# Widening the one-hot matmul path from a few edge groups to 57/64/64, with an 11-row tile window and padded 1104-column one-hot tiles

A Trainium2 kernel in raw Bass, reviewed for correctness before it was run.

## The reference

~~~python
import numpy as np
import jax
import jax.numpy as jnp
def _softmax(x, axis=-1):
    return jax.nn.softmax(x, axis=axis)
def _gelu(x):
    return jax.nn.gelu(x, approximate=True)
def _silu(x):
    return jax.nn.silu(x)
def _sigmoid(x):
    return jax.nn.sigmoid(x)
def _layernorm(x, axis=-1, eps=1e-05):
    m = jnp.mean(x, axis=axis, keepdims=True)
    v = jnp.var(x, axis=axis, keepdims=True)
    return (x - m) / jnp.sqrt(v + eps)
def _scatter_add(tgt, idx, src, axis=0):
    return tgt.at[idx].add(src)
def _segment_sum(src, seg, n):
    return jax.ops.segment_sum(src, seg, n)
kernel_name = 'mk_gnn_preln_d2_gnn_r8_8cc54d'
def setup_inputs(seed: int=0):
    np.random.seed(seed)
    _w = jnp.asarray
    def _rec_inputs():
        import jax
        import jax.numpy as jnp
        _gk = jax.random.key(seed)
        x = -0.000202 + 1 * jax.random.normal(jax.random.fold_in(_gk, 1), (12500, 64), jnp.float32)
        _s = jax.random.randint(jax.random.fold_in(_gk, 2), (100000,), 0, 12500, jnp.int32)
        _d = jax.random.randint(jax.random.fold_in(_gk, 3), (100000,), 0, 12500, jnp.int32)
        _loop = jnp.arange(12500, dtype=jnp.int32)
        src = jnp.concatenate([_s, _d, _loop])
        dst = jnp.concatenate([_d, _s, _loop])
        _o = jnp.argsort(dst, stable=True)
        src = src[_o]
        dst = dst[_o]
        edge_attr_64 = -8.16379e-05 + 0.999858 * jax.random.normal(jax.random.fold_in(_gk, 12), (212500, 64), jnp.float32)
        return (x, src, dst, edge_attr_64)
    x, src, dst, edge_attr_64 = _rec_inputs()
    def _L0_gnn_setup():
        import jax, jax.numpy as jnp
        import numpy as np
        N_NODES = 12500
        N_EDGES = 200000
        EMB = 64
        BN_EPS = 1e-05
        key = jax.random.key(seed)
        ks = jax.random.split(key, 8)
        node_feats = jax.random.normal(ks[0], (N_NODES, EMB), dtype=jnp.float32)
        edge_feats = jax.random.normal(ks[1], (N_EDGES, EMB), dtype=jnp.float32)
        src = jax.random.randint(ks[2], (N_EDGES,), 0, N_NODES, dtype=jnp.int32)
        dst = jax.random.randint(ks[3], (N_EDGES,), 0, N_NODES, dtype=jnp.int32)
        lim1 = 1.0 / np.sqrt(EMB)
        lim2 = 1.0 / np.sqrt(2 * EMB)
        W1 = jax.random.uniform(ks[4], (EMB, 2 * EMB), minval=-lim1, maxval=lim1, dtype=jnp.float32)
        b1 = jax.random.uniform(ks[5], (2 * EMB,), minval=-lim1, maxval=lim1, dtype=jnp.float32)
        W2 = jax.random.uniform(ks[6], (2 * EMB, EMB), minval=-lim2, maxval=lim2, dtype=jnp.float32)
        b2 = jax.random.uniform(ks[7], (EMB,), minval=-lim2, maxval=lim2, dtype=jnp.float32)
        bn_gamma = jnp.ones((EMB,), dtype=jnp.float32)
        bn_beta = jnp.zeros((EMB,), dtype=jnp.float32)
        return {'node_feats': node_feats, 'edge_feats': edge_feats, 'src': src, 'dst': dst, 'W1': W1, 'b1': b1, 'W2': W2, 'b2': b2, 'bn_gamma': bn_gamma, 'bn_beta': bn_beta}
    _L0_gnn_all = _L0_gnn_setup()
    _L0_gnn_in = {k: v for k, v in _L0_gnn_all.items() if k in ('W1', 'b1', 'W2', 'b2', 'bn_gamma', 'bn_beta')}
    del _L0_gnn_all
    def _L1_gnn_setup():
        import jax, jax.numpy as jnp
        import numpy as np
        N = 12500
        E = 200000
        IN_C = 64
        HID_C = 64
        OUT_C = 64
        GW = 0.8
        EPS = 1e-05
        def _gcn_conv(x, W, b, src, dst, enorm, n):
            xw = x @ W
            msg = xw[src] * enorm[:, None]
            out = jax.ops.segment_sum(msg, dst, num_segments=n)
            return out + b
        key = jax.random.key(seed)
        ks = jax.random.split(key, 8)
        node_features = jax.random.normal(ks[0], (N, IN_C), dtype=jnp.float32)
        edges = jax.random.randint(ks[1], (2, E), 0, N, dtype=jnp.int64)
        s1 = 1.0 / np.sqrt(IN_C)
        s2 = 1.0 / np.sqrt(HID_C)
        W1 = jax.random.uniform(ks[2], (IN_C, HID_C), jnp.float32, -s1, s1)
        b1 = jnp.zeros((HID_C,), jnp.float32)
        W2 = jax.random.uniform(ks[3], (HID_C, OUT_C), jnp.float32, -s2, s2)
        b2 = jnp.zeros((OUT_C,), jnp.float32)
        ln_w = jnp.ones((1,), jnp.float32)
        ln_b = jnp.zeros((1,), jnp.float32)
        return {'node_features': node_features, 'edges': edges, 'W1': W1, 'b1': b1, 'W2': W2, 'b2': b2, 'ln_w': ln_w, 'ln_b': ln_b}
    _L1_gnn_all = _L1_gnn_setup()
    _L1_gnn_in = {k: v for k, v in _L1_gnn_all.items() if k in ('W1', 'b1', 'W2', 'b2', 'ln_w', 'ln_b')}
    del _L1_gnn_all
    return {'x': x, 'src': src, 'dst': dst, 'edge_attr_64': edge_attr_64, 'L0_gnn_W1': _L0_gnn_in['W1'], 'L0_gnn_b1': _L0_gnn_in['b1'], 'L0_gnn_W2': _L0_gnn_in['W2'], 'L0_gnn_b2': _L0_gnn_in['b2'], 'L0_gnn_bn_gamma': _L0_gnn_in['bn_gamma'], 'L0_gnn_bn_beta': _L0_gnn_in['bn_beta'], 'L1_gnn_W1': _L1_gnn_in['W1'], 'L1_gnn_b1': _L1_gnn_in['b1'], 'L1_gnn_W2': _L1_gnn_in['W2'], 'L1_gnn_b2': _L1_gnn_in['b2'], 'L1_gnn_ln_w': _L1_gnn_in['ln_w'], 'L1_gnn_ln_b': _L1_gnn_in['ln_b']}
def reference(x, src, dst, edge_attr_64, L0_gnn_W1, L0_gnn_b1, L0_gnn_W2, L0_gnn_b2, L0_gnn_bn_gamma, L0_gnn_bn_beta, L1_gnn_W1, L1_gnn_b1, L1_gnn_W2, L1_gnn_b2, L1_gnn_ln_w, L1_gnn_ln_b):
    import jax
    import jax.numpy as jnp
    def _L0_gnn_ref(node_feats, edge_feats, src, dst, W1, b1, W2, b2, bn_gamma, bn_beta):
        import jax, jax.numpy as jnp
        import numpy as np
        N_NODES = 12500
        N_EDGES = 200000
        EMB = 64
        BN_EPS = 1e-05
        n_nodes = node_feats.shape[0]
        msg = node_feats[src] + edge_feats
        agg = jax.ops.segment_sum(msg, dst, num_segments=n_nodes)
        h = jax.nn.relu(agg @ W1 + b1) @ W2 + b2
        mean = jnp.mean(h, axis=0)
        var = jnp.mean(jnp.square(h - mean), axis=0)
        h = (h - mean) * jax.lax.rsqrt(var + BN_EPS) * bn_gamma + bn_beta
        return h
    def _L1_gnn_ref(node_features, edges, W1, b1, W2, b2, ln_w, ln_b):
        import jax, jax.numpy as jnp
        import numpy as np
        N = 12500
        E = 200000
        IN_C = 64
        HID_C = 64
        OUT_C = 64
        GW = 0.8
        EPS = 1e-05
        def _gcn_conv(x, W, b, src, dst, enorm, n):
            xw = x @ W
            msg = xw[src] * enorm[:, None]
            out = jax.ops.segment_sum(msg, dst, num_segments=n)
            return out + b
        n = node_features.shape[0]
        loops = jnp.arange(n, dtype=edges.dtype)
        src = jnp.concatenate([edges[0], loops])
        dst = jnp.concatenate([edges[1], loops])
        deg = jax.ops.segment_sum(jnp.ones_like(dst, dtype=node_features.dtype), dst, num_segments=n)
        dis = jnp.where(deg > 0, jax.lax.rsqrt(deg), 0.0)
        enorm = dis[src] * dis[dst]
        h = jax.nn.relu(_gcn_conv(node_features, W1, b1, src, dst, enorm, n))
        x = GW * h + (1.0 - GW) * h
        x = jax.nn.relu(_gcn_conv(x, W2, b2, src, dst, enorm, n))
        mean = jnp.mean(x)
        var = jnp.mean((x - mean) ** 2)
        x = (x - mean) * jax.lax.rsqrt(var + EPS) * ln_w + ln_b
        return x
    edge_index = jnp.stack([src, dst])
    h = jnp.maximum(_layernorm(x, axis=-1), 0.0)
    x = x + _L0_gnn_ref(h, edge_attr_64, src, dst, L0_gnn_W1, L0_gnn_b1, L0_gnn_W2, L0_gnn_b2, L0_gnn_bn_gamma, L0_gnn_bn_beta)
    h = jnp.maximum(_layernorm(x, axis=-1), 0.0)
    x = x + _L1_gnn_ref(h, edge_index, L1_gnn_W1, L1_gnn_b1, L1_gnn_W2, L1_gnn_b2, L1_gnn_ln_w, L1_gnn_ln_b)
    return x
_drawn_inputs = setup_inputs
def setup_inputs(seed=0):
    import zlib
    import numpy as np
    out = dict(_drawn_inputs(seed))
    spreads = {'L0_gnn_bn_gamma': (1.0, 0.2),
     'L0_gnn_bn_beta': (0.0, 0.1),
     'L1_gnn_b1': (0.0, 0.1),
     'L1_gnn_b2': (0.0, 0.1)}
    factors = {'L0_gnn_b1': 6.486, 'L0_gnn_b2': 8.0}
    for name, (base, spread) in spreads.items():
        noise = np.random.default_rng([zlib.crc32(name.encode()), seed]).standard_normal(out[name].shape)
        drawn = base * np.exp(spread * noise) if base else spread * noise
        out[name] = jnp.asarray(drawn.astype(out[name].dtype))
    for name, factor in factors.items():
        out[name] = (out[name] * factor).astype(out[name].dtype)
    return out
~~~

## The kernel before

This version passed the check below.

Parts that the change does not touch are left out, as marked.

~~~python
from contextlib import ExitStack
import concourse.bass as bass
from concourse import mybir
ALU = mybir.AluOpType
ACT = mybir.ActivationFunctionType
F32 = mybir.dt.float32
I32 = mybir.dt.int32
F16 = mybir.dt.float16
BF16 = mybir.dt.bfloat16
X = mybir.AxisListType.X
ds = bass.ds
P = 128
F = 64
HID = 128
PN = 125
W = 128
NT = 10
VR = 12
NSLOT = 4
NEDGE = 4
NS = 2
NOH = 3
LAG = 11
DENSE = (4, 5, 5)
EPS = 1e-05
MAGIC = 12582912.0
GW = 0.8
class Sem:
    def __init__(self, handle):
        self.h = handle
        self.n = 0
    def inc(self, ins, by=1):
        ins.then_inc(self.h, by)
        self.n += by
        return (self.h, self.n)
def kernel_body(nc, x, src, dst, edge, W01, b01, W02, b02, gamma, beta,
                          W11, b11, W12, b12, ln_w, ln_b, out):
    N = x.shape[0]
    E = src.shape[0]
    J = N // PN
    G = E // (P * NT)
    R = (E - G * P * NT) // 2
    assert N == J * PN and 1 < R <= P and E == G * P * NT + 2 * R
    NG = G + 1
    JF = J * F
    dense = [min(d, G) for d in DENSE]
    DM = max(dense)
    DG = min(dense)
    DT = DM * NT
    VJ = VR * J
    KC = 4 * J
    assert KC <= 512 and VR == 12 and NT * VR <= P and VJ <= 2048
    pe, act, dve, pool, sp = nc.tensor, nc.scalar, nc.vector, nc.gpsimd, nc.sync
    def wait(eng, *points):
        for h, n in points:
            eng.wait_ge(h, n)
    with ExitStack() as ctx:
        def sb(name, shape, dt=F32):
            return ctx.enter_context(nc.sbuf_tensor(name, shape, dt))
        def sem(name):
            return Sem(ctx.enter_context(nc.semaphore(name)))
        def dram(name, shape):
            return nc.dram_tensor(name, shape, F32, kind="Internal").ap()
        tables = [dram(f"table{k}", [N, F]) for k in range(3)]
        deg_dram = dram("deg_dram", [1, N])
        x1_dram = dram("x1_dram", [N, F])
        o_A = [3 * J * F // 2, 3 * J * F // 2 + P * J // 2]
        o_oh = o_A[1] + P * J // 2
        o_ob = o_oh + NOH * VJ // 2
        o_g = o_ob + NT * PN
        o_e = o_g + NSLOT * NT * F
        o_S = o_e + NEDGE * NT * (F + 1)
        o_v = o_S + NS * NT * W
        AR = o_v + 2 * (F + W)
        acc = sb("acc", [P, N + W])
        arena = sb("arena", [P, AR])
        X1 = arena[:, 0:JF]
        H = arena[:, o_A[0]:o_A[0] + JF]
        C = arena[:, o_A[1]:o_A[1] + JF]
        mean = arena[:, o_v:o_v + J]
        var = arena[:, o_v + J:o_v + 2 * J]
        pst = arena[:, o_e:o_e + (J + 7) // 8 * F].rearrange("p (c f) -> p c f", f=F)
        assert JF == P * J // 2 and 2 * J <= AR - o_v
        srcT = sb("srcT", [P, NT, G - DG], I32)
        relT = sb("relT", [P, NT, G])
        keyT = sb("keyT", [P, DT])
        hibT = sb("hibT", [P, DT])
        rowT = sb("rowT", [P, DM])
        iota16 = sb("iota16", [P, VJ], F16)
        mt = sb("mt", [P, 4])
        src_l = sb("src_l", [P, 2], I32)
        dst_l = sb("dst_l", [P, 2], I32)
        dstb_l = sb("dstb_l", [P, 1], I32)
        rel_l = sb("rel_l", [P, 5])
        base = sb("base", [1, NG], I32)
        iota_i = sb("iota_i", [P, W], I32)
        iota = sb("iota", [P, W])
        rowid = sb("rowid", [P, 1], I32)
        rowf = sb("rowf", [P, 1])
        ident = sb("ident", [P, P])
        ones = sb("ones", [P, P])
        w01 = sb("w01", [F, HID])
        w02 = sb("w02", [HID, F])
        w11 = sb("w11", [F + 1, F])
        w12 = sb("w12", [F + 1, F])
        w12a = sb("w12a", [F, F])
        w12b = sb("w12b", [F + 1, F])
        b01c = sb("b01c", [HID, 1])
        rows = sb("rows", [P, 3, F])
        lnwb = sb("lnwb", [P, 2])
        dis = sb("dis", [P, J])
        dis2 = sb("dis2", [P, J])
        st = sb("st", [P, 4, F])
        sc = sb("sc", [P, 8])
        epst = sb("epst", [P, 1])
        mm = sb("mm", [P, 16])
        flag = sb("flag", [1, 1], I32)
        g_src = sb("g_src", [P, NT], I32)
        g_dst = sb("g_dst", [P, NT], I32)
        g_cur = sb("g_cur", [P, NT])
        psum = ctx.enter_context(nc.psum_tensor("psum", [P, 8, 512], F32))
        ps_b = [psum[:, 3 * i:3 * i + 3, :] for i in range(2)]
        ps_v = psum[:, 6, 0:3 * F]
        ps_g = psum[:, 7, 0:W]
        ps_t = [psum[:, i, :] for i in range(2)]
        ps_h = [psum[:, 3 + i, :] for i in range(2)]
        ps_s = psum[:, 6, :]
        Xs = arena[:, 0:o_A[0]].bitcast(BF16).rearrange("p (j s f) -> p j s f", s=3, f=F)
        A = [arena[:, o:o + P * J // 2].bitcast(BF16) for o in o_A]
        def part(o, k, n):
            return arena[:, o + k * n:o + (k + 1) * n]
        def oh(k):
            return part(o_oh, k, VJ // 2).bitcast(F16)
        def ob(k):
            return part(o_ob, k, NT * PN // 2).bitcast(F16).rearrange("p (t b) -> p t b", b=PN)
        def gbuf(k):
            return part(o_g, k, NT * F).rearrange("p (t f) -> p t f", f=F)
        def ebuf(k):
            return part(o_e, k, NT * (F + 1)).rearrange("p (t f) -> p t f", f=F + 1)
        def sbuf(k):
            return part(o_S, k, NT * W).rearrange("p (t w) -> p t w", w=W)
        def vbuf(k):
            return part(o_v, k, F + W)
        s_c = sem("s_c")
        s_in = [sem(f"s_in{i}") for i in range(6)]
        s_v = sem("s_v")
        s_a = sem("s_a")
        s_p = sem("s_p")
        s_k = sem("s_k")
        s_tab = sem("s_tab")
        s_deg = sem("s_deg")
        s_out = sem("s_out")
        s_gat = [sem(f"s_gat{i}") for i in range(NSLOT)]
        s_edg = [sem(f"s_edg{i}") for i in range(NEDGE)]
        s_oh = sem("s_oh")
        s_bld = sem("s_bld")
        s_ev = sem("s_ev")
        s_app = sem("s_app")
        s_fld = sem("s_fld")
        s_pre = sem("s_pre")
        s_sq = sem("s_sq")
        s_x1 = sem("s_x1")
        s_S = sem("s_S")
        s_mm = sem("s_mm")
        s_add = sem("s_add")
        s_pass = sem("s_pass")
        t_src = sem("t_src")
        t_dst = sem("t_dst")
        t_edg = sem("t_edg")
        t_gat = sem("t_gat")
        t_gd = sem("t_gd")
        t_cur = sem("t_cur")
        t_S = sem("t_S")
        t_mm = sem("t_mm")
        t_add = sem("t_add")
        t_end = sem("t_end")
        def V(ins):
            p = s_v.inc(ins)
            wait(dve, p)
            return p
        edge_g = edge[0:G * P * NT, :].rearrange("(g p t) f -> g p t f", p=P, t=NT)
        edge_r = edge[G * P * NT:E, :].rearrange("(p t) f -> p t f", t=2)
        src_g = src[0:G * P * NT].rearrange("(g p t) -> g p t", p=P, t=NT)
        dst_g = dst[0:G * P * NT].rearrange("(g p t) -> g p t", p=P, t=NT)
        src_r = src[G * P * NT:E].rearrange("(p t) -> p t", t=2)
        dst_r = dst[G * P * NT:E].rearrange("(p t) -> p t", t=2)
        blocks = [(b, min(P, G - b)) for b in range(0, G, P)]
        NB = len(blocks)
        EG = P * NT
        def raw(k, b, r):
            return acc[0:r, (k * NB + b) * EG:(k * NB + b + 1) * EG]
        tblocks = [(b, min(P, DT - b)) for b in range(0, DT, P)]
        TB = len(tblocks)
        o_raw = 2 * NB * EG
        def raw_t(k, b, r):
            o = o_raw + (k * TB + b) * P
            return acc[0:r, o:o + P]
        assert o_raw + 2 * TB * P <= N + W and o_oh + 2 * NB * EG + 5 * TB * P + P <= o_v
        xv = x.rearrange("(p j) f -> p (j f)", p=PN)
        for k, a in ((0, dst), (1, src)):
            for b, (g0, r) in enumerate(blocks):
                rows_d = a[g0 * EG:(g0 + r) * EG].rearrange("(g e) -> g e", e=EG)
                p_raw = s_in[k].inc(sp.dma_start(raw(k, b, r).bitcast(I32), rows_d), 16)
            for b, (t0, r) in enumerate(tblocks):
                rows_d = a[t0 * P:(t0 + r) * P].rearrange("(g e) -> g e", e=P)
                p_raw = s_in[k].inc(sp.dma_start(raw_t(k, b, r).bitcast(I32), rows_d), 16)
            if k == 0:
                p_dst = p_raw
            else:
                p_src = p_raw
        NCH = 4
        JC = J // NCH if J % NCH == 0 else J
        NCH = J // JC
        p_x = []
        for c in range(NCH):
            s = s_in[2] if c == 0 else sem(f"s_xc{c}")
            p_x.append(s.inc(act.dma_start(X1[0:PN, c * JC * F:(c + 1) * JC * F],
                                           xv[:, c * JC * F:(c + 1) * JC * F]), 16))
        s_in[3].inc(sp.dma_start(base[0:1, 0:G], dst[0:G * EG].rearrange("(g e) -> e g", e=EG)[0:1, :],
                                allow_slow_non_contiguous=True), 16)
        s_in[3].inc(sp.dma_start(base[0:1, G:NG], dst[G * EG:G * EG + 1].rearrange("(a b) -> a b", a=1)), 16)
        s_in[3].inc(sp.dma_start(src_l[0:R, :], src_r), 16)
        s_in[3].inc(sp.dma_start(dst_l[0:R, :], dst_r), 16)
        p_small = s_in[3].inc(sp.dma_start(
            dstb_l[0:R, :], dst[G * EG:G * EG + 1].rearrange("(a b) -> a b", a=1).broadcast_to([R, 1])), 16)
        for t, a in ((w01[:, :], W01), (w02[:, :], W02), (w11[0:F, :], W11), (w12[0:F, :], W12),
                     (w11[F:F + 1, :], b11.rearrange("(a b) -> a b", a=1)),
                     (w12b[F:F + 1, :], b12.rearrange("(a b) -> a b", a=1))):
            s_in[4].inc(sp.dma_start(t, a), 16)
        s_in[4].inc(sp.dma_start(b01c[:, :], b01.rearrange("(a b) -> a b", b=1)), 16)
        for i, a in enumerate((b02, gamma, beta)):
            s_in[4].inc(sp.dma_start(rows[:, i, :], a.rearrange("(a b) -> a b", a=1).broadcast_to([P, F])), 16)
        for i, a in enumerate((ln_w, ln_b)):
            p_w = s_in[4].inc(sp.dma_start(lnwb[:, i:i + 1], a.rearrange("(a b) -> a b", a=1).broadcast_to([P, 1])), 16)
        p_i0 = s_k.inc(pool.iota(iota_i[:, :], pattern=[[1, W]], base=0, channel_multiplier=0))
        p_i1 = s_k.inc(pool.iota(rowid[:, :], pattern=[[0, 1]], base=0, channel_multiplier=1))
        iota_w = C[:, 0:VJ].bitcast(I32)
        p_i1 = s_k.inc(pool.iota(iota_w[:, :], pattern=[[1, VJ]], base=0, channel_multiplier=0))
        wait(dve, p_i1)
        p_i16 = V(dve.tensor_copy(iota16[:, :], iota_w))
        V(dve.tensor_copy(iota[:, :], iota_i[:, :]))
        V(dve.tensor_copy(rowf[:, :], rowid[:, :]))
        p_id = V(dve.tensor_scalar(ident[:, :], iota[:, 0:P], rowf[:, 0:1], None, ALU.is_equal))
        V(dve.memset(epst[:, :], EPS))
        V(dve.memset(mm[:, :], 0.0))
        p_ones = V(dve.memset(ones[:, :], 1.0))
        relf = [part(o_oh, b, EG)[0:r] for b, (g0, r) in enumerate(blocks)]
        srcf = [part(o_oh, NB + b, EG)[0:r] for b, (g0, r) in enumerate(blocks)]
        o_t = o_oh + 2 * NB * EG
        def tile_f(k):
            return part(o_t, k, TB * P)
        rowf_g = part(o_t + 5 * TB * P, 0, P)
        wait(dve, p_dst)
        for b, (g0, r) in enumerate(blocks):
            V(dve.tensor_copy(relf[b], raw(0, b, r).bitcast(I32)))
            V(dve.tensor_copy(mm[0:r, 15:16], relf[b][:, 0:1]))
            V(dve.tensor_scalar(relf[b], relf[b], mm[0:r, 15:16], None, ALU.subtract))
            V(dve.tensor_reduce(mm[0:r, 4 * b:4 * b + 1], relf[b], X, ALU.max))
            V(dve.tensor_reduce(mm[0:r, 4 * b + 1:4 * b + 2], relf[b], X, ALU.min))
        wait(dve, p_src)
        for b, (g0, r) in enumerate(blocks):
            p_raw2 = V(dve.tensor_copy(srcf[b], raw(1, b, r).bitcast(I32)))
        tdst, tsrc, tkey, tb, tq_ = (tile_f(i) for i in range(5))
        V(dve.memset(mt[:, :], 0.0))
        for b, (t0, r) in enumerate(tblocks):
            c0, c1 = b * P, (b + 1) * P
            V(dve.tensor_copy(tdst[0:r, c0:c1], raw_t(0, b, r).bitcast(I32)))
            V(dve.tensor_copy(tsrc[0:r, c0:c1], raw_t(1, b, r).bitcast(I32)))
            V(dve.tensor_copy(mt[0:r, 0:1], tdst[0:r, c0:c0 + 1]))
            V(dve.tensor_scalar(tdst[0:r, c0:c1], tdst[0:r, c0:c1], mt[0:r, 0:1], None, ALU.subtract))
            V(dve.tensor_reduce(mt[0:r, 1:2], tdst[0:r, c0:c1], X, ALU.max))
            V(dve.tensor_reduce(mt[0:r, 2:3], tdst[0:r, c0:c1], X, ALU.min))
            V(dve.tensor_scalar(mt[0:r, 1:2], mt[0:r, 1:2], float(W - VR), None, ALU.add))
            V(dve.tensor_tensor(mm[0:r, 4:5], mm[0:r, 4:5], mt[0:r, 1:2], ALU.max))
            V(dve.tensor_tensor(mm[0:r, 5:6], mm[0:r, 5:6], mt[0:r, 2:3], ALU.min))
            a, q = tsrc[0:r, c0:c1], tq_[0:r, c0:c1]
            V(dve.tensor_scalar(q, a, 1.0 / J, 0.5 / J - 0.5, ALU.mult, ALU.add))
            V(dve.tensor_scalar(q, q, MAGIC, None, ALU.add))
            V(dve.tensor_scalar(tb[0:r, c0:c1], q, MAGIC, None, ALU.subtract))
            V(dve.scalar_tensor_tensor(out=q, in0=tb[0:r, c0:c1], scalar=-float(J), in1=a,
                                       op0=ALU.mult, op1=ALU.add))
            p_tile = V(dve.scalar_tensor_tensor(out=tkey[0:r, c0:c1], in0=tdst[0:r, c0:c1], scalar=float(J),
                                                in1=q, op0=ALU.mult, op1=ALU.add))
        V(dve.memset(rowf_g, 0.0))
        NRB = [(g0, min(r, DM - g0)) for g0, r in blocks if g0 < DM]
        assert len(NRB) == 1
        rD = NRB[0][1]
        p_rows = V(dve.tensor_tensor(
            rowf_g[0:rD, 0:NT * VR].rearrange("p (t r) -> p t r", r=VR),
            relf[0][0:rD, 0:EG:P].rearrange("p (t a) -> p t a", a=1).broadcast_to([rD, NT, VR]),
            iota[0:rD, 0:VR].rearrange("p (a r) -> p a r", a=1).broadcast_to([rD, NT, VR]), ALU.add))
        wait(dve, p_small)
        V(dve.tensor_copy(rel_l[0:R, 0:2], dst_l[0:R, :]))
        V(dve.tensor_copy(rel_l[0:R, 4:5], dstb_l[0:R, :]))
        V(dve.tensor_scalar(rel_l[0:R, 2:4], rel_l[0:R, 0:2], rel_l[0:R, 4:5], None, ALU.subtract))
        V(dve.tensor_copy(mm[0:R, 12:14], rel_l[0:R, 2:4]))
        V(dve.tensor_reduce(mm[:, 14:15], mm[:, 0:14], X, ALU.max))
        V(dve.tensor_reduce(mm[:, 15:16], mm[:, 0:14], X, ALU.min))
        V(dve.tensor_scalar(mm[:, 0:1], mm[:, 14:15], float(W - 1), None, ALU.is_gt))
        V(dve.tensor_scalar(mm[:, 1:2], mm[:, 15:16], 0.0, None, ALU.is_lt))
        p_f = V(dve.tensor_tensor(mm[:, 2:3], mm[:, 0:1], mm[:, 1:2], ALU.add))
        tq = []
        k = 0
        free = {}
        nt_b = 512 // G if G < 512 else 1
        nt_b = min(nt_b, NT)
        for what, mats in (("src", srcf), ("rel", relf)):
            for t0 in range(0, NT, nt_b):
                n = min(nt_b, NT - t0)
                pt = ps_t[k % 2]
                wait(pe, p_raw2, p_id, *([free[k - 2]] if k >= 2 else []))
                for i in range(n):
                    for b, (g0, r) in enumerate(blocks):
                        last = pe.transpose(pt[:, i * G + g0:i * G + g0 + r],
                                            mats[b][:, t0 + i:EG:NT], ident[0:r, 0:r])
# ... lines 316 to 351 left out
        p_zero = V(dve.memset(acc[:, :], 0.0))
        engines = [pe, act, dve, pool, sp]
        for eng in engines:
            wait(eng, p_flag)
        fv = nc.values_load(flag[0:1, 0:1], engines=[e.engine for e in engines], min_val=0, max_val=1)
        def bc_f(t, j0, j1):
            return t[0:PN, j0:j1].rearrange("p (j a) -> p j a", a=1).broadcast_to([PN, j1 - j0, F])
        def v3(t, j0, j1):
            return t[0:PN, j0 * F:j1 * F].rearrange("p (j f) -> p j f", f=F)
        def norm_table(k, ready, scale):
            done, part_b = [], []
            for c in range(NCH):
# ... lines 364 to 370 left out
                else:
                    wait(pool, p)
                    p = s_k.inc(pool.tensor_tensor(v3(H, j0, j1), v3(X1, j0, j1), bc_f(mean, j0, j1),
                                                   ALU.subtract))
                wait(act, p)
# ... lines 376 to 383 left out
            for c in range(NCH):
# ... lines 385 to 393 left out
                s_tab.inc(sp.dma_start(tables[k].rearrange("(p j) f -> p (j f)", p=PN)[:, j0 * F:j1 * F],
                                       H[0:PN, j0 * F:j1 * F]), 16)
            return done
        def split_table(ready):
            for c in range(NCH):
# ... lines 399 to 401 left out
                for i in range(3):
# ... lines 403 to 408 left out
                    src_t = C
            return p
        turn = {"S": 0, "g": 0, "w": 0}
        point = {}
        def jobs_of(nt, gb, eb):
            jobs = [(eb, t, F + 1) for t in range(nt)] if eb is not None else []
            if gb is not None:
                jobs[1:1] = [(gb, t, F) for t in range(nt)]
            return jobs
        def run_jobs(ps, jobs, S, parts, row=None):
            n = len(jobs) + (row is not None)
# ... lines 420 to 422 left out
            for i, job in enumerate(order):
# ... lines 424 to 426 left out
                else:
                    buf, t, m = job
                    last = pe.matmul(ps[0:m, :], buf[0:parts, t, 0:m], S[0:parts, t, :], start=a, stop=z)
            return last
        def fast_pass(k):
            rows_a = F + 1 if k == 0 else F
            D = dense[k]
# ... lines 434 to 442 left out
            while wins or gl:
                at = (q + 1) * span / (n_uses + 1)
                q += 1
                if wins and (wins[0][0] <= at or not gl):
                    ready_at, i = wins.pop(0)
                    events.append((max(at, ready_at), 2, "win", i))
# ... lines 449 to 460 left out
            def shape(u):
                return (P, NT) if u[1] < G else (R, 2)
            def make_S(upto):
                while made["S"] < min(upto, len(order_s)):
# ... lines 465 to 469 left out
                    if g < G:
                        rel = relT[:, :, g:g + 1].broadcast_to([P, NT, W])
                        it = iota[:, :].rearrange("p (a w) -> p a w", a=1).broadcast_to([P, NT, W])
                        ins = dve.tensor_tensor(sbuf(n % NS), rel, it, ALU.is_equal)
                    else:
                        rel = rel_l[0:R, 2:4].rearrange("p (t a) -> p t a", a=1).broadcast_to([R, 2, W])
                        it = iota[0:R, :].rearrange("p (a w) -> p a w", a=1).broadcast_to([R, 2, W])
                        ins = dve.tensor_tensor(sbuf(n % NS)[0:R, 0:2, :], rel, it, ALU.is_equal)
                    point["S", n] = s_S.inc(ins)
            def gather(upto):
                while made["g"] < min(upto, len(order_g)):
# ... lines 481 to 484 left out
                    if ("gfree", n - NSLOT) in point:
                        wait(pool, point["gfree", n - NSLOT])
                    for t in range(nt):
                        idx = srcT[:, t, g - DG:g - DG + 1] if g < G else src_l[0:R, t:t + 1]
                        point["gat", n] = s_gat[n % NSLOT].inc(pool.indirect_dma_start(
                            out=gbuf(n % NSLOT)[0:parts, t, :], out_offset=None, in_=tables[k],
                            in_offset=bass.IndirectOffsetOnAxis(ap=idx, axis=0)), 16)
            def load_edges(upto):
                while k == 0 and made["e"] < min(upto, len(uses)):
                    n = made["e"]
                    g = uses[n][1]
                    made["e"] += 1
                    if n >= NEDGE:
                        wait(sp, point["efree", n - NEDGE])
                    if g < G:
                        d = sp.dma_start(ebuf(n % NEDGE)[:, :, 0:F], edge_g[g])
                    else:
                        d = sp.dma_start(ebuf(n % NEDGE)[0:R, 0:2, 0:F], edge_r)
                    point["edg", n] = s_edg[n % NEDGE].inc(d, 16)
            pend = None
            now = want = 0
            def settle(s=None):
                nonlocal pend
                if pend is not None and (s is None or s >= pend[3]):
                    add(*pend[0:2])
                    make_S(pend[2])
                    pend = None
            def add(w, g):
                wait(dve, point["mm", w])
                if ("add", w - 1) in point:
                    wait(dve, point["add", w - 1])
                b = dve.value_load(base[0:1, g:g + 1], min_val=0, max_val=N - 1)
                win = acc[0:rows_a, ds(b, W)]
                point["add", w] = s_add.inc(dve.tensor_tensor(win, win, ps_g[0:rows_a, :], ALU.add))
            def make_ob(i):
                if i < D:
                    if ("bld", k, i * NT - NT - 1) in point:
                        wait(dve, point["bld", k, i * NT - NT - 1])
                    src_v = hibT[:, i * NT:(i + 1) * NT].rearrange("p (t a) -> p t a", a=1)
                    it = iota16[:, 0:PN].rearrange("p (a b) -> p a b", a=1).broadcast_to([P, NT, PN])
                    point["ob", i] = s_oh.inc(dve.tensor_tensor(ob(i % 2), src_v.broadcast_to([P, NT, PN]), it,
                                                                ALU.is_equal))
            def make_oh(s):
                if s < steps:
                    if s >= NOH:
                        wait(dve, point["bld", k, s - NOH])
                    point["oh", s] = s_oh.inc(dve.tensor_scalar(oh(s % NOH), iota16[:, :], keyT[:, s:s + 1], None,
                                                                ALU.is_equal))
            def step(s):
                i, t = s // NT, s % NT
                if t == 4:
                    make_ob(i + 1)
                make_oh(s + NOH - 1)
                if s - LAG - 1 >= 0 and (s - LAG) % NT == 0:
                    fold((s - LAG - 1) // NT)
                settle(s)
                if s < steps:
                    wait(pe, point["oh", s])
                    if t == 0:
                        wait(pe, point["ob", i])
                    if s >= 2:
                        wait(pe, point["ev", s - 2])
                    for c in range(3):
                        last = pe.matmul(ps_b[s % 2][0:PN, c, 0:KC], ob(i % 2)[:, t, :],
                                         oh(s % NOH)[:, c * KC:(c + 1) * KC], start=True, stop=True)
                    point["bld", k, s] = s_bld.inc(last)
                a = s - LAG
                if 0 <= a < steps:
                    ai, at = a // NT, a % NT
                    if at == 0:
                        wait(pe, point["ev", ai * NT + NT - 1])
                        if ai >= 1:
                            wait(pe, point["fold", ai - 1])
                    for j in range(at * J // NT, (at + 1) * J // NT):
                        last = pe.matmul(ps_v, A[ai % 2][0:PN, j:(P - 1) * J + j + 1:J],
                                         Xs[0:PN, j, :, :], start=(j == 0), stop=(j == J - 1))
                    if at == NT - 1:
                        point["app", ai] = s_app.inc(last)
                if s < steps:
                    wait(act, point["bld", k, s])
                    if t == 0 and i >= 2:
                        wait(act, point["app", i - 2])
                    point["ev", s] = s_ev.inc(act.copy(
                        A[i % 2][0:PN, t * VJ:(t + 1) * VJ].rearrange("p (c k) -> p c k", c=3),
                        ps_b[s % 2][0:PN, :, 0:KC]))
            def fold(i):
                if i >= D:
                    return
                wait(dve, point["app", i])
                if i >= 2:
                    wait(dve, point["win", i - 2])
                v = vbuf(i % 2)
                point["fold", i] = s_fld.inc(dve.tensor_reduce(
                    v[:, 0:F], ps_v.rearrange("p (s f) -> p f s", s=3), X, ALU.add))
                point["row", i] = s_fld.inc(dve.tensor_scalar(
                    v[:, F:F + W], iota[:, :], rowT[:, i:i + 1], None, ALU.is_equal))
            def use(u):
                nonlocal pend, want
                kind, g = u
                parts, nt = shape(u)
                n_e, w = seq_e[u], seq_w[u]
                settle()
                if u in seq_s:
                    wait(pe, point["S", seq_s[u]])
                S = sbuf(seq_s[u] % NS) if u in seq_s else None
                gb = row = eb = None
                if k == 0:
                    eb = ebuf(n_e % NEDGE)
                if kind == "win":
                    wait(pe, point["row", g])
                    row = vbuf(g % 2)
                    if k == 0:
                        wait(pe, point["edg", n_e])
                elif k == 0:
                    wait(dve, point["gat", seq_g[u]], point["edg", n_e])
                    p = s_pre.inc(dve.tensor_tensor(eb[0:parts, 0:nt, 0:F], eb[0:parts, 0:nt, 0:F],
                                                    gbuf(seq_g[u] % NSLOT)[0:parts, 0:nt, :], ALU.add))
                    point["gfree", seq_g[u]] = p
                    wait(pe, p)
                else:
                    wait(pe, point["gat", seq_g[u]])
                    gb = gbuf(seq_g[u] % NSLOT)
                if w > 0:
                    wait(pe, point["add", w - 1])
                last = run_jobs(ps_g, jobs_of(nt, gb, eb), S, parts, row)
                p = s_mm.inc(last)
                point["mm", w] = p
                if kind == "win":
                    point["win", g] = p
                elif k > 0:
                    point["gfree", seq_g[u]] = p
                if u in seq_s:
                    point["Sfree", seq_s[u]] = p
                    want = order_s.index(u) + 1 + NS
                if kind == "gat":
                    gather(order_g.index(u) + 1 + NSLOT)
                if k == 0:
                    point["efree", n_e] = p
                    load_edges(n_e + 1 + NEDGE)
                pend = (w, g, want, now + 2)
            gather(NSLOT)
            load_edges(NEDGE)
            make_ob(0)
            for s in range(NOH - 1):
                make_oh(s)
            make_S(NS)
            for _, _, kind, v in events:
                if kind == "step":
                    step(v)
                    now = v
                else:
                    use((kind, v))
            settle()
            wait(dve, point["add", turn["w"] + len(uses) - 1])
            turn["S"] += len(s_uses)
            turn["g"] += len(order_g)
            turn["w"] += len(uses)
        def take(eng, s, n=1):
            eng.wait_ge(s.h, n)
            eng.sem_clear(s.h)
        def slow_group(k, g, parts, nt):
# ... lines 646 to 655 left out
            if k == 0:
                sp.dma_start(ebuf(0)[0:parts, 0:nt, 0:F], e).then_inc(t_edg.h, 16)
            take(pool, t_src, 16)
            for t in range(nt):
                pool.indirect_dma_start(
                    out=gbuf(0)[0:parts, t, :], out_offset=None, in_=tables[k],
                    in_offset=bass.IndirectOffsetOnAxis(ap=g_src[0:parts, t:t + 1], axis=0)).then_inc(t_gat.h, 16)
            pool.wait_ge(t_gat.h, 16 * nt)
            pool.dma_reset(range(t_gat.h.num, t_gat.h.num + 1))
            pool.sem_clear(t_gat.h)
            pool.sem_inc(t_gd.h, 1)
            take(dve, t_dst, 16)
            dve.tensor_copy(g_cur[0:parts, 0:nt], g_dst[0:parts, 0:nt]).then_inc(t_cur.h, 1)
# ... lines 669 to 672 left out
            with nc.Fori(0, (N + W - 1) // W, 1, engines=[pe.engine, dve.engine]) as w:
                cur = g_cur[0:parts, 0:nt].rearrange("p (t a) -> p t a", a=1).broadcast_to([parts, nt, W])
                it = iota[0:parts, :].rearrange("p (a w) -> p a w", a=1).broadcast_to([parts, nt, W])
                dve.tensor_tensor(sbuf(0)[0:parts, 0:nt, :], cur, it, ALU.is_equal).then_inc(t_S.h, 1)
                take(pe, t_S)
# ... lines 678 to 694 left out
        def run_pass(k, acc_ready, ready):
            tab = (s_tab.h, s_tab.n)
            wait(pool, p_srcT, p_small, p_t, tab)
            wait(sp, p_t)
            for q in range(2):
# ... lines 700 to 710 left out
            for q in range(2):
                p = V(dve.memset(A[q][0:PN, NT * VJ:P * J], 0.0))
            wait(pe, p_xs, p)
            wait(act, p)
# ... lines 715 to 719 left out
            wait(dve, p)
            return p
        done = norm_table(0, p_x, None)
        p_acc = run_pass(0, p_zero, done)
# ... lines 724 to 727 left out
        def bc_row(t, n):
            return t.rearrange("p (a f) -> p a f", a=1).broadcast_to([PN, n, F])
        wait(sp, p_acc)
        p_xr = s_x1.inc(sp.dma_start(X1[0:PN, :], xv), 16)
        wait(pool, p_xr, p_w)
        p_xb = s_k.inc(pool.tensor_tensor(v3(X1, 0, J), v3(X1, 0, J), bc_row(rows[0:PN, 2, :], J), ALU.add))
        acc_j = acc[:, 0:N].rearrange("f (p j) -> f j p", j=J)
        wait(pe, p_w, p_acc)
# ... lines 736 to 738 left out
        JH = 4
        assert J % 2 == 0
        chunks = [(j, min(J, j + JH)) for j in range(0, J, JH)]
        hid, up, freed = {}, {}, {}
# ... lines 743 to 753 left out
        for c, (j0, j1) in enumerate(chunks):
# ... lines 755 to 757 left out
            wait(pe, hid[c])
            if c % 2 == 0 and c >= 4:
                wait(pe, freed[c // 2 - 2])
            for j in range(j0, j1):
# ... lines 762 to 772 left out
        NP = c // 2 + 1
        def node_sum(n, *terms):
# ... lines 775 to 778 left out
            wait(dve, p)
            return p
        def partials():
            V(dve.tensor_reduce(st[0:PN, 3, :], pst[0:PN, 0:NP, :].rearrange("p c f -> p f c"), X, ALU.add))
# ... lines 783 to 802 left out
        NP = NCH
# ... lines 804 to 819 left out
        def self_loops(ready):
            freed = {}
            accv = acc[0:F, 0:N].rearrange("f (p j) -> f j p", j=J)
            for c, j0 in enumerate(range(0, J, 4)):
# ... lines 824 to 832 left out
                freed[c] = s_a.inc(act.copy(accv[:, j0:j1, :], ps_h[c % 2][0:F, 0:(j1 - j0) * PN]
                                            .rearrange("f (j p) -> f j p", p=PN)))
            return freed[c]
        V(dve.tensor_scalar(w12a[:, :], w12[0:F, :], GW, None, ALU.mult))
        p_w12 = V(dve.scalar_tensor_tensor(out=w12b[0:F, :], in0=w12[0:F, :], scalar=1.0 - GW, in1=w12a[:, :],
# ... lines 838 to 856 left out
        def to_table(c, j0, j1, ps):
# ... lines 858 to 860 left out
            if c % 4 == 3 or j1 == J:
                a = c // 4 * 32
                wait(sp, p)
                s_tab.inc(sp.dma_start(tables[2].rearrange("(p j) f -> p (j f)", p=PN)[:, a * F:j1 * F],
                                       H[0:PN, a * F:j1 * F]), 16)
            return p
        by_node(w11, to_table)
        p_acc = run_pass(2, self_loops(p_h[-1]), [p_h[min(len(p_h) - 1, ((c + 1) * JC - 1) // 8)] for c in range(NCH)])
        wait(sp, p_acc)
        p_xr = s_x1.inc(sp.dma_start(X1[0:PN, :], x1_dram.rearrange("(p j) f -> p (j f)", p=PN)), 16)
        def to_rows(c, j0, j1, ps):
            p = V(dve.scalar_tensor_tensor(out=v3(C, j0, j1), in0=ps, scalar=0.0, in1=bc_f(dis, j0, j1),
                                           op0=ALU.max, op1=ALU.mult))
            V(dve.tensor_reduce(mm[0:PN, c:c + 1], C[0:PN, j0 * F:j1 * F], X, ALU.add))
            return p
        by_node(w12b, to_rows)
        NC = (J + 7) // 8
        assert NC <= 16
        V(dve.tensor_reduce(sc[0:PN, 0:1], mm[0:PN, 0:NC], X, ALU.add))
        node_sum(1, sc[0:PN, 0:1])
# ... lines 881 to 911 left out
_INS = ['x', 'src', 'dst', 'edge_attr_64', 'L0_gnn_W1', 'L0_gnn_b1', 'L0_gnn_W2', 'L0_gnn_b2',
        'L0_gnn_bn_gamma', 'L0_gnn_bn_beta', 'L1_gnn_W1', 'L1_gnn_b1', 'L1_gnn_W2', 'L1_gnn_b2',
        'L1_gnn_ln_w', 'L1_gnn_ln_b']
def kernel(**inputs):
# ... lines 916 to 921 left out
    for name in _INS:
        a = _np.ascontiguousarray(inputs[name])
        arrays[f"in_{name}_dram"] = a
        args.append(nc.dram_tensor(f"in_{name}_dram", a.shape, _mybir.dt.from_np(a.dtype), kind="ExternalInput").ap())
    out = nc.dram_tensor("out_0_dram", inputs['x'].shape, _mybir.dt.float32, kind="ExternalOutput").ap()
    kernel_body(nc, *args, out)
    r = _run(nc, [arrays], core_ids=[0])
    return r.results[0]["out_0_dram"]
~~~

## The change

The kernel replaces indirect gathers for the first D edge groups of each pass with one-hot matmuls. These build a count matrix A per group and multiply it by a three-way bf16 split of the node table. The change moves about a third of the groups onto that path, `DENSE = (57, 64, 64)`, to relieve the gather queue. It also narrows the destination window per 128-edge tile from 12 to 11 rows. As 11·J does not divide into the three PSUM banks in equal chunks of a multiple of four columns, the one-hot is padded to `VP = 3 * KC` columns, and the overlapping evacuations are ordered on ScalarE.

~~~diff
--- before.py
+++ after.py
@@ -14,15 +14,15 @@
 HID = 128
 PN = 125
 W = 128
 NT = 10
-VR = 12
+VR = 11
 NSLOT = 4
 NEDGE = 4
 NS = 2
 NOH = 3
 LAG = 11
-DENSE = (4, 5, 5)
+DENSE = (57, 64, 64)
 EPS = 1e-05
 MAGIC = 12582912.0
 GW = 0.8
 class Sem:
@@ -47,10 +47,11 @@
     DM = max(dense)
     DG = min(dense)
     DT = DM * NT
     VJ = VR * J
-    KC = 4 * J
-    assert KC <= 512 and VR == 12 and NT * VR <= P and VJ <= 2048
+    KC = (VJ + 11) // 12 * 4
+    VP = 3 * KC
+    assert KC <= 512 and NT * VR <= P and VP <= 2048 and (NT - 1) * VJ + VP <= P * J
     pe, act, dve, pool, sp = nc.tensor, nc.scalar, nc.vector, nc.gpsimd, nc.sync
     def wait(eng, *points):
         for h, n in points:
             eng.wait_ge(h, n)
@@ -65,9 +66,9 @@
         deg_dram = dram("deg_dram", [1, N])
         x1_dram = dram("x1_dram", [N, F])
         o_A = [3 * J * F // 2, 3 * J * F // 2 + P * J // 2]
         o_oh = o_A[1] + P * J // 2
-        o_ob = o_oh + NOH * VJ // 2
+        o_ob = o_oh + NOH * VP // 2
         o_g = o_ob + NT * PN
         o_e = o_g + NSLOT * NT * F
         o_S = o_e + NEDGE * NT * (F + 1)
         o_v = o_S + NS * NT * W
@@ -85,9 +86,9 @@
         relT = sb("relT", [P, NT, G])
         keyT = sb("keyT", [P, DT])
         hibT = sb("hibT", [P, DT])
         rowT = sb("rowT", [P, DM])
-        iota16 = sb("iota16", [P, VJ], F16)
+        iota16 = sb("iota16", [P, VP], F16)
         mt = sb("mt", [P, 4])
         src_l = sb("src_l", [P, 2], I32)
         dst_l = sb("dst_l", [P, 2], I32)
         dstb_l = sb("dstb_l", [P, 1], I32)
@@ -129,9 +130,9 @@
         A = [arena[:, o:o + P * J // 2].bitcast(BF16) for o in o_A]
         def part(o, k, n):
             return arena[:, o + k * n:o + (k + 1) * n]
         def oh(k):
-            return part(o_oh, k, VJ // 2).bitcast(F16)
+            return part(o_oh, k, VP // 2).bitcast(F16)
         def ob(k):
             return part(o_ob, k, NT * PN // 2).bitcast(F16).rearrange("p (t b) -> p t b", b=PN)
         def gbuf(k):
             return part(o_g, k, NT * F).rearrange("p (t f) -> p t f", f=F)
@@ -233,10 +234,10 @@
         for i, a in enumerate((ln_w, ln_b)):
             p_w = s_in[4].inc(sp.dma_start(lnwb[:, i:i + 1], a.rearrange("(a b) -> a b", a=1).broadcast_to([P, 1])), 16)
         p_i0 = s_k.inc(pool.iota(iota_i[:, :], pattern=[[1, W]], base=0, channel_multiplier=0))
         p_i1 = s_k.inc(pool.iota(rowid[:, :], pattern=[[0, 1]], base=0, channel_multiplier=1))
-        iota_w = C[:, 0:VJ].bitcast(I32)
-        p_i1 = s_k.inc(pool.iota(iota_w[:, :], pattern=[[1, VJ]], base=0, channel_multiplier=0))
+        iota_w = C[:, 0:VP].bitcast(I32)
+        p_i1 = s_k.inc(pool.iota(iota_w[:, :], pattern=[[1, VP]], base=0, channel_multiplier=0))
         wait(dve, p_i1)
         p_i16 = V(dve.tensor_copy(iota16[:, :], iota_w))
         V(dve.tensor_copy(iota[:, :], iota_i[:, :]))
         V(dve.tensor_copy(rowf[:, :], rowid[:, :]))
@@ -563,10 +564,12 @@
                 if s < steps:
                     wait(act, point["bld", k, s])
                     if t == 0 and i >= 2:
                         wait(act, point["app", i - 2])
+                    if t > 0:
+                        wait(act, point["ev", s - 1])
                     point["ev", s] = s_ev.inc(act.copy(
-                        A[i % 2][0:PN, t * VJ:(t + 1) * VJ].rearrange("p (c k) -> p c k", c=3),
+                        A[i % 2][0:PN, t * VJ:t * VJ + VP].rearrange("p (c k) -> p c k", c=3),
                         ps_b[s % 2][0:PN, :, 0:KC]))
             def fold(i):
                 if i >= D:
                     return
~~~

## The check

The check is the build for the chip, then a run in the instruction-level simulator with its race detector on. The run must end, and the outputs must be finite and agree with the reference within bounds. The ways it can end:

A. it passes
B. a data race: two accesses to the same memory (SBUF, PSUM or DRAM) that nothing orders, a PSUM bank conflict among them
C. a semaphore race: a wait that different increments can meet, or an increment or clear that is not ordered with a wait and can change what the wait sees
D. deadlock or hang: instructions wait on each other for ever, whether the build finds the cycle, the simulator stops, or the run times out
E. NaN or inf turns up in an output or on the way
F. wrong values: finite, but they differ from the reference by more than the check allows
G. a read of memory that was never written or still holds another tile's data, or an access out of bounds
H. the build refuses the kernel: no space, an operand or instruction that the hardware rules do not allow, or a check of the builder such as low-precision accumulation
I. the chip stops the program with an error

## The review, before the run

The numbers are N=12500, J=100, G=166, R=10, VJ=1100, KC=368, VP=1104, DM=64, DG=57, DT=640, TB=5, NB=2.

**Overlapping evacuations.** `A[i % 2][0:PN, t * VJ:t * VJ + VP]` spills four columns into tile t+1.
- The next copy overwrites those columns after `wait(act, point["ev", s - 1])`, so the write-after-write is ordered.
- At t=9 the spill hits columns 11000..11003, which `dve.memset(A[q][0:PN, NT * VJ:P * J], 0.0)` zeroed. `wait(act, p)` orders the two.
- The spilled values are zero: on the fast path keys reach at most 10·100+99 = 1099, while the pad columns of `iota16` hold 1100..1103.
- At t=0, `point["app", i - 2]` protects reuse. With LAG=11 that point is emitted earlier in the same step.

**Shapes.** Three chunks of 368 fit a 512-column bank. `oh(k)` is 552 words, or 1104 f16. Integers up to 1103 are exact in f16. The last write ends at 11004, below 12800.

**Window check.** `mt` adds W−VR = 117, so a tile span above 10 sets the flag and selects the slow path. Degrees are about 1+Poisson(16). A 128-edge tile needs ten whole nodes inside it to overflow, which is about 3e-5 per tile and 2% over 640 tiles. The slow path should still be correct.

**Scratch aliasing.** With TB=5 the tile scratch runs from 27520 to 30848.
- It now covers all four edge buffers (27866..30466) and part of `sbuf(0)`. The assert holds: 30848 ≤ 33026.
- SP edge loads follow `wait(sp, p_t)`, and pool gathers wait on `p_t` too.
- In the passing version the scratch already covered the start of `ebuf(0)`, including parts of `tb` and `rowf_g`. The ones-column setup and `p_t` must therefore already come after that scratch.
- `make_S` runs on DVE after `keyT`, `hibT` and `rowT` are ready, so the `rowf_g` read by PE is finished.
- The A-tail memset now starts at word 5500 instead of 6000. That is still inside the last 25-column chunk of H and C, so chunk-level waits still cover it.

**Scheduling.** Every `point[...]` wait names an instruction emitted earlier, so the straight-line pass has no cycle.
- There are 167 uses over about 582 or 652 steps, one every 3.5 to 3.9 steps. A window becomes ready only every ten.
- Windows do not back up. `win` i−2 is emitted well before `fold(i)` waits for it, so no stale key from an earlier pass is used.
- `ob`, `oh`, `vbuf`, `ps_b` and `ps_v` keep their rotation waits. D=4 and 5 already exercised the i≥2 branches.

**Semaphores.** `s_in[0]` and `s_in[1]` gain four more loads each and are waited at their totals. `s_gat` carries fewer increments. `s_oh` grows to about two thousand.

**Space.** Visible SBUF tensors sum to about 210,140 bytes per partition, up from 208,070. The Trainium skill page "SBUF — State Buffer" gives roughly 208 KiB usable, or 212,992 bytes. It fits, with under 3 KB left for padding.

**Indices and numerics.** `srcT[:, t, g - DG]` is valid for g≥57 and for the later passes at g≥64. `len(NRB) == 1` holds with rD=64. Rows 110..127 of A are zero. Counts are exact in bf16, and three bf16 parts carry the fp32 table closely.

**Least trusted place.** The tile transposes after `tq = []` are not shown. DT grew from 50 to 640, while `ps_t` holds 512 columns. Packing every block into one bank would overflow. The `tblocks` list, each entry at most 128 wide, suggests per-block handling, but no shown line proves it. Next come the SBUF margin and the widened scratch.

Chances: A 80%, B 6%, C 1%, D 2%, E 1%, F 3%, G 2%, H 4%, I 1%.

Forecast: A.

## The result

The version passed the check.

## An earlier try

An earlier version of this change failed with a data race:

~~~text
RaceCondition: Single-core race (core 0)
WRITE(arena) without proper synchronization with prior op WRITE(arena) which is Activation instruction #25, but this WRITE is only synchronized with Activation instructions through #24.
Prior Instruction I-939 : ACT TensorCopy wait:S[s_bld]>=1 out=[dt.bfloat16@arena_set+19200:[[66820, 125], [1, 1104]]] in=[dt.float32@psum_set:[[4096, 125], [512, 3], [1, 368]]]  update:S[s_ev]++1
Current Instruction I-947 : ACT TensorCopy wait:S[s_bld]>=2 out=[dt.bfloat16@arena_set+20300:[[66820, 125], [1, 1104]]] in=[dt.float32@psum_set+1536:[[4096, 125], [512, 3], [1, 368]]]  update:S[s_ev]++1
~~~

From that version to this one:

~~~diff
--- before.py
+++ after.py
@@ -559,18 +559,20 @@
                     for j in range(at * J // NT, (at + 1) * J // NT):
                         last = pe.matmul(ps_v, A[ai % 2][0:PN, j:(P - 1) * J + j + 1:J],
                                          Xs[0:PN, j, :, :], start=(j == 0), stop=(j == J - 1))
                     if at == NT - 1:
                         point["app", ai] = s_app.inc(last)
                 if s < steps:
                     wait(act, point["bld", k, s])
                     if t == 0 and i >= 2:
                         wait(act, point["app", i - 2])
+                    if t > 0:
+                        wait(act, point["ev", s - 1])
                     point["ev", s] = s_ev.inc(act.copy(
                         A[i % 2][0:PN, t * VJ:t * VJ + VP].rearrange("p (c k) -> p c k", c=3),
                         ps_b[s % 2][0:PN, :, 0:KC]))
             def fold(i):
                 if i >= D:
                     return
                 wait(dve, point["app", i])
                 if i >= 2:
                     wait(dve, point["win", i - 2])
~~~

## Which parts matter

Each of these was run through the same check:

- the change without its part at lines 18 to 18 (from `VR = 12`) of the kernel before: passed the check
- the change without its part at lines 24 to 24 (from `DENSE = (4, 5, 5)`) of the kernel before: passed the check
- the change without its part at lines 237 to 568 (from `iota_w = C[:, 0:VJ].bitcast(I32)`) of the kernel before: was refused by the build ("AssertionError: tensor_copy free size mismatch: AP[0] has 1104 elements per partition, AP[1] has 1100 elements per partition /   line 928, in kernel: kernel_body(nc, *args, out) /   line 241, in kernel_body: p_i16 = V(dve.tensor_copy(iota16[:, :], iota_w))")

## Why

The riskiest change is the padded evacuation. With J=100 and VR=11, `VJ` is 1100, `KC` is 368 and `VP` is 1104, so each ScalarE copy into `A[i % 2][0:PN, t * VJ:t * VJ + VP]` writes four columns that belong to tile t+1. The copy for t+1 must land last, or the spilled zeros would erase counts there. The ordering is `if t > 0: wait(act, point["ev", s - 1])`.

The earlier try decides this point, because it differs only by that wait. Its report names two ScalarE writes of 1104 columns, at bf16 offsets 19200 and 20300. `o_A[0]` is 9600 words, which is 19200 bf16 elements, so these are tiles 0 and 1 of `A[0]`. The waits `S[s_bld]>=1` and `>=2` place them at s=0 and s=1 of the first pass. They share 20300 to 20303, and nothing ordered them although one engine issued both. The wait cannot deadlock, because `ev` s-1 is incremented by an earlier instruction of the same queue.

At t=0 the wait is not needed. The previous copy went to the other A buffer, and reuse of this one is held by `wait(act, point["app", i - 2])`. The PE reached that `app` only after `wait(pe, point["ev", ai * NT + NT - 1])`. With LAG=11, the step s=10(ai+2) emits the last accumulation of ai before its own copy.

At t=9 the copy ends at column 11004, inside the 12800 columns of A. It rewrites 11000 to 11003, which the tail memset had cleared, and `wait(act, p)` follows that memset. The new values are zero too. Fast-path keys reach 10·100+99 = 1099, while the pad columns of `iota16` hold 1100 to 1103.

The pad must exist in every array involved. The run without the part from `iota_w = C[:, 0:VJ].bitcast(I32)` was refused by the build, with 1104 elements against 1100. That run stops before the copies, so it says nothing about the wait.

The run with VR kept at 12 passed. There `VP` equals `VJ` (1200), so nothing overlaps. The run with the old `DENSE` and VR=11 also passed. The padding and the larger dense set therefore each pass this check alone, and neither relies on the other to pass.

The larger dense set stretches the tile scratch to TB=5, from word 27520 to 30848. It covers the edge buffers (27866 to 30466) and reaches into `sbuf(0)`. The assert allows up to `o_v` = 33026. The edge loads and gathers come after `wait(sp, p_t)` and the pool wait on `p_t`. The old scratch (27520 to 28288) already ran into `ebuf(0)`, which then began at 28010, so an overlap with the first edge buffer had passed before; the overlaps with the other edge buffers and `sbuf(0)` are new. Had the scratch passed `o_v`, the assert would have stopped the build (not run).

The narrower window is guarded by data. A tile with a row more than 10 past its first row lifts the maximum above 127 through `float(W - VR)` and sets the flag. The earlier race report names fast-pass instructions, which points to these inputs taking the fast path.

Not settled: the slow path under VR=11, other inputs, and removing the tail memset were not run. The left-out lines, with the tile transposes and the event ordering among them, are vouched for only by the runs that passed.

## On a chip

The pass covers one set of inputs and shows no speed, so neither the gain from fewer gathers nor a window overflow on other data is settled; this rests on the code. The page "VectorE: DVE Perf Modes" reports stale same-engine reads on trn2 when no semaphore separates two Vector instructions. Nothing shown measures two overlapping ScalarE writes, but the added semaphore wait means the kernel does not depend on that.

## The review in hindsight

The forecast was right. The deciding step was the first one: it found that the copy "spills four columns into tile t+1", named `wait(act, point["ev", s - 1])` as what orders the two writes, and then checked the last tile and the reuse of the buffer separately. The earlier try shows that this was a place where the change could fail. The arithmetic on the scratch range and on the pad values also holds.

One step was thinner than its wording. "`win` i−2 is emitted well before `fold(i)` waits for it" rests on an average spacing of uses. The keys of `point["win", g]` carry no pass number, so in the second or third pass a late window could meet an old value from an earlier pass without any error at build time. Placing `fold(i)` at s = 10i+21 against the emission of window i−2 would have been firmer, though part of that schedule is left out above. The least trusted place, the tile transposes, turned out sound; those lines are also left out.

## What to carry to other kernels

When a tile is padded so that its write runs into the next tile, treat consecutive writes as overlapping even on one engine: the simulator's race detector asked for a semaphore between two ScalarE copies that shared four columns. Check the first and last tile of each buffer separately, for reuse and for the end of the allocation. Carry the padded size through every array that feeds the operation, since one left at the old size made the build refuse the kernel.
